# A change to a kernel

A Trainium2 kernel in raw Bass. Each change is traced through the code before it is run; then its result is given, and at the end why.

## The inputs

From the reference program:

~~~python
kernel_name = 'mk_metaformer_d1_conv_nchw256_r2_66d7ad'
_drawn_inputs = setup_inputs
def setup_inputs(seed: int=0):
    np.random.seed(seed)
    _w = jnp.asarray
    def _rec_inputs():
        import jax
        import jax.numpy as jnp
        _gk = jax.random.key(seed)
        x = -0.000125 + 0.9999 * jax.random.normal(jax.random.fold_in(_gk, 1), (32, 128, 32, 32), jnp.float32)
        return x
    x = _rec_inputs()
    def _L0_conv_setup():
        import jax, jax.numpy as jnp
        from jax import lax
        import numpy as np
        K = 3
        PAD = 1
        STRIDE = 1
        key = jax.random.key(seed)
        ks = jax.random.split(key, 6)
        b, c, h, w = (32, 128, 32, 32)
        dim = 128
        x = jax.random.normal(ks[0], (b, c, h, w), dtype=jnp.float32)
        w1 = jax.random.normal(ks[1], (dim * K * K, dim), dtype=jnp.float32) * 0.02
        b1 = jax.random.normal(ks[2], (dim * K * K,), dtype=jnp.float32) * 0.02
        w2 = jax.random.normal(ks[3], (dim * K * K, dim), dtype=jnp.float32) * 0.02
        b2 = jax.random.normal(ks[4], (dim * K * K,), dtype=jnp.float32) * 0.02
        bias = jnp.zeros((dim,), dtype=jnp.float32)
        return {'x': x, 'w1': w1, 'b1': b1, 'w2': w2, 'b2': b2, 'bias': bias}
    _L0_conv_all = _L0_conv_setup()
    _L0_conv_in = {k: v for k, v in _L0_conv_all.items() if k in ('w1', 'b1', 'w2', 'b2', 'bias')}
    del _L0_conv_all
    def _L0_ffn_setup():
        import jax, jax.numpy as jnp
        import numpy as np
        TOP_K = 2
        key = jax.random.key(seed)
        ks = jax.random.split(key, 4)
        B, L, D, H, E = (8, 2048, 128, 512, 8)
        s = 0.02
        return {'x': jax.random.normal(ks[0], (B, L, D), jnp.float32), 'Wg': jax.random.normal(ks[1], (D, E), jnp.float32) * s, 'bg': jnp.zeros((E,), jnp.float32), 'W1': jax.random.normal(ks[2], (E, D, H), jnp.float32) * s, 'b1': jnp.zeros((E, H), jnp.float32), 'W2': jax.random.normal(ks[3], (E, H, D), jnp.float32) * s, 'b2': jnp.zeros((E, D), jnp.float32)}
    _L0_ffn_all = _L0_ffn_setup()
    _L0_ffn_in = {k: v for k, v in _L0_ffn_all.items() if k in ('Wg', 'bg', 'W1', 'b1', 'W2', 'b2')}
    del _L0_ffn_all
    return {'x': x, 'L0_conv_w1': _L0_conv_in['w1'], 'L0_conv_b1': _L0_conv_in['b1'], 'L0_conv_w2': _L0_conv_in['w2'], 'L0_conv_b2': _L0_conv_in['b2'], 'L0_conv_bias': _L0_conv_in['bias'], 'L0_ffn_Wg': _L0_ffn_in['Wg'], 'L0_ffn_bg': _L0_ffn_in['bg'], 'L0_ffn_W1': _L0_ffn_in['W1'], 'L0_ffn_b1': _L0_ffn_in['b1'], 'L0_ffn_W2': _L0_ffn_in['W2'], 'L0_ffn_b2': _L0_ffn_in['b2']}
def setup_inputs(seed=0):
    import zlib
    import numpy as np
    out = dict(_drawn_inputs(seed))
    spreads = {'L0_conv_bias': (0.0, 0.33),
     'L0_ffn_bg': (0.0, 0.741),
     'L0_ffn_b1': (0.0, 0.8),
     'L0_ffn_b2': (0.0, 0.467)}
    factors = {'L0_ffn_Wg': 3.31, 'L0_ffn_W1': 6.1, 'L0_ffn_W2': 5.562}
    for name, (base, spread) in spreads.items():
        noise = np.random.default_rng([zlib.crc32(name.encode()), seed]).standard_normal(out[name].shape)
        drawn = base * np.exp(spread * noise) if base else spread * noise
        out[name] = jnp.asarray(drawn.astype(out[name].dtype))
    for name, factor in factors.items():
        out[name] = (out[name] * factor).astype(out[name].dtype)
    return out
~~~

## The kernel

This version passes the check below. Parts that the changes do not touch are left out, as marked.

~~~python
from contextlib import ExitStack
import concourse.bass as bass
from concourse import mybir
ALU = mybir.AluOpType
ACT = mybir.ActivationFunctionType
AX_X = mybir.AxisListType.X
F32 = mybir.dt.float32
F16 = mybir.dt.float16
BF16 = mybir.dt.bfloat16
I32 = mybir.dt.int32
U32 = mybir.dt.uint32
P = 128
# ... lines 13 to 19 left out
class Chain:
    def __init__(self, eng, sem, per_round):
        self.eng, self.sem, self.per_round, self.base, self.n = eng, sem, per_round, 0, 0
    def begin(self, n):
        self.base, self.n = n * self.per_round, 0
    def begin_at(self, base):
        self.base, self.n = base, 0
    def mark(self, ins):
        self.n += 1
        ins.then_inc(self.sem, 1)
    def wait(self):
        self.eng.wait_ge(self.sem, self.base + self.n)
    def link(self, ins):
        self.mark(ins)
        self.wait()
    def end(self):
        assert self.n == self.per_round, (self.n, self.per_round)
def conv_moe_block(nc, x, conv_w1, conv_b1, conv_w2, conv_b2, conv_bias, Wg, bg, W1, b1, W2, b2, out):
    NIMG, C, HH, WW = x.shape
    PIX = HH * WW
    NBLK = PIX // P
    NTOK = NIMG * PIX
    E, D, H = W1.shape
# ... lines 43 to 45 left out
    assert C == P and D == P and NBLK * P == PIX
    NU, NB2 = NIMG // 2, 2 * NBLK
# ... lines 48 to 56 left out
    NPAIR = E * (E - 1) // 2
# ... lines 58 to 61 left out
    NREG = max(NUP, NPAIR - NUP)
    T = 2 * P
    TB = T // P
    CAP = NTOK + 2 * T
    OFF = [a * (2 * E - a - 1) // 2 for a in range(E - 1)]
    NT = (NTOK + NPAIR * (T - 1)) // T
    NT_COLS = -(-NT // P)
    KS = 32
    QF = (NIMG // 2) * KS
# ... lines 71 to 74 left out
    assert NT + QF < JUMP
    assert 4 * NBLK == KS and KS >= NPAIR and PIX == 4 * QTR
    RW = D + 5
    W_LO, W_HI, ID, NMR, RSTD = range(D, D + 5)
    O_1H, O_1L, O_2, O_B2 = 0, H, 2 * H, 4 * H
    EW = 4 * H + D
    RING = 12
# ... lines 82 to 87 stand in the diff
    x_v = x.rearrange("n c h w -> n c (h w)")
    out_v = out.rearrange("n c h w -> n c (h w)")
    row = lambda v, n: v.rearrange("(a n) -> a n", a=1)
    with ExitStack() as ctx:
        def sb(name, shape, dt=F32, held=ctx):
            return held.enter_context(nc.sbuf_tensor(name, shape, dt))
        def psum(name, cols):
            return ctx.enter_context(nc.psum_tensor(name, [P, cols], F32))
        def sem(name):
            return ctx.enter_context(nc.semaphore(name))
# ... lines 98 to 100 left out
        ident = sb("ident", [P, P])
# ... lines 102 to 107 left out
        pair_base = sb("pair_base", [P, NPAIR])
        tile_no = sb("tile_no", [P, NT_COLS])
        pad_rows = sb("pad_rows", [P, TB, RW])
# ... lines 111 to 119 left out
        b2st = sb("b2st", [P, E * D])
        b2_e = wall_e[:, :, O_B2:EW]
        b2low = sb("b2low", [P, E * D], F16)
# ... lines 123 to 130 left out
        psA = psum("psA", 1024)
# ... lines 132 to 135 left out
        R_CNT, R_TAP = NB2 * NPAIR, (NB2 + 1) * NPAIR
        assert R_TAP + 4 * TAPS <= 512 and NB2 * G <= 512
        psVar, psConv = psV[:, 0:HALF], psV[:, HALF:2 * HALF]
        s_load = sem("weights_loaded")
        s_stage = sem("stage_loaded")
        s_const = sem("constants_made")
        s_ones, s_centre = sem("ones_made"), sem("centre_w_made")
        s_high2 = sem("w2_high")
        s_b2, s_b1 = sem("b2_loaded"), sem("b1_negated")
        s_high, s_low = sem("weights_high"), sem("weights_low")
        s_shift = sem("w1_centred")
        s_setup_pe = sem("setup_products")
        s_setup_act, s_setup_low = sem("setup_act"), sem("setup_low")
        pool16_ready = sem("pool16_ready")
        s_setup_dve = sem("setup_dve")
        x_in = [sem(f"x_in{j}") for j in range(4)]
        xc_ready, sq_ready, var_ready, ln_ready, sd_ready = map(sem, ("xc_ready", "sq_ready", "var_ready", "ln_ready", "sd_ready"))
        l_ready, sum_ready = sem("l_ready"), sem("sum_ready")
        tap_ready, z_ready, ez_ready, taps_ready, diag_ready, conv_ready = map(
            sem, ("tap_ready", "z_ready", "ez_ready", "taps_ready", "diag_ready", "conv_ready"))
        cv_ready, x_used, x1_ready = map(sem, ("cv_ready", "x_used", "x1_ready"))
        tok_ready, stat_ready, ssq_ready, tln_ready, rstd_ready, kept = map(
            sem, ("tok_ready", "stat_ready", "ssq_ready", "tln_ready", "rstd_ready", "kept"))
        lg_ready, gap_ready, e2_ready, pairs_ready, rank_ready, idx_ready = map(
            sem, ("lg_ready", "gap_ready", "e2_ready", "pairs_ready", "rank_ready", "idx_ready"))
        rank_read, routed_ready = sem("rank_read"), sem("routed_ready")
        rows_out = [sem(f"rows_out{j}") for j in range(5)]
        ch_tap, ch_win, ch4, chb = map(sem, ("dve_tap_logits", "dve_window", "dve_s4", "dve_b"))
        tab_ready, tab_turned, tab_in, padded, need_ready = map(sem, ("tab_ready", "tab_turned", "tab_in", "padded", "need_ready"))
        row_in = [sem(f"row_in{r}") for r in range(RING)]
        y_out = [sem(f"y_out{r}") for r in range(RING)]
        xn_done, row_seen = sem("xn_done"), sem("row_seen")
        xT_ready, xh_done, xl_done, h_ready, g_done, hi_dve, hi_act, lo_done, y_ready, ya_done, yt_done = map(
            sem, ("xT_ready", "xh_done", "xl_done", "h_ready", "g_done", "hi_dve", "hi_act", "lo_done", "y_ready",
                  "ya_done", "yt_done"))
        ye_in = [sem(f"ye_in{j}") for j in range(4)]
        yT_ready, o_ready = sem("yT_ready"), sem("o_ready")
        o_out = [sem(f"o_out{j}") for j in range(4)]
        yq_in = [sem(f"yq_in{c}") for c in range(4)]
        oq_out = [sem(f"oq_out{c}") for c in range(4)]
        oq_done = sem("oq_done")
# ... lines 177 to 183 left out
        rstd, nmr = ([sb(f"{n}{p}", [P, NB2]) for p in range(2)] for n in ("rstd", "nmr"))
        lg, lg2, eq, sc, m1h, m2h, mh = (sb(n, [P, NB2, E]) for n in ("lg", "lg2", "eq", "sc", "m1h", "m2h", "mh"))
        m1, m2, s1, s2, gap, den, wa, flag, idf = (sb(n, [P, NB2]) for n in ("m1", "m2", "s1", "s2", "gap", "den", "wa", "flag", "idf"))
        gaps, e2 = (sb(n, [P, NB2, 2]) for n in ("gaps", "e2"))
        pairs = sb("pairs", [P, NB2, NPAIR], BF16)
        by2, by4, by8, by16 = (sb(f"pairs_by{n}", [P, NB2 // n, NPAIR], BF16) for n in (2, 4, 8, 16))
        pos = sb("pos", [P, NB2, NPAIR])
        hist = sb("hist", [P, (NU + 1) * NPAIR])
        idx = [sb(f"idx{p}", [P, NB2], I32) for p in range(3)]
        zero28 = sb("zero28", [P, NPAIR])
        cw_flat = cw[:, :, :].rearrange("p a k -> p (a k)")
        up_to, new, tend, jump = (cw_flat[:, a:a + n] for a, n in ((0, QF + KS), (QF + KS, QF), (2 * QF + KS, QF), (3 * QF + KS, QF)))
        base_i = sb("base_i", [P, NPAIR], I32)
        tp, tst, trow, ta, tb_, tt1, down_, tq, over = (sb(n, [P, NT_COLS]) for n in ("tp", "tst", "trow", "ta", "tb", "tt1", "grows_down", "queue_at", "over"))
        tq_i = sb("tq_i", [P, NT_COLS], I32)
        past = sb("past", [P, NT_COLS, E - 2])
        off_k, off_step = sb("off_k", [P, E - 2]), sb("off_step", [P, E - 2])
        tab = sb("tab", [1, NT_COLS * P], I32)
        need = sb("need", [1, 2], I32)
        tab_off = sb("tab_off", [1, NT_COLS * P * 2], I32)
        phase_a = ExitStack()
        xb = [sb(f"xb{j}", [P, PIX], held=phase_a) for j in range(4)]
        sq = sb("sq", [P, PIX], held=phase_a)
        lnv = sb("lnv", [P, PIX], held=phase_a)
        sd = sb("sd", [P, PIX], held=phase_a)
        seen, spare = lnv[:, 0:NU * NPAIR], lnv[:, QF:QF + NU * NPAIR].bitcast(I32)
        sel = lnv[:, QF:2 * QF]
        lp = [sb(f"lp{j}", [P, PH, PW], held=phase_a) for j in range(4)]
        x1 = [sb(f"x1_{j}", [P, PIX], held=phase_a) for j in range(4)]
        diag = [sb(f"diag{k}", [P, len(taps_pe[k]), P], held=phase_a) for k in range(2)]
        cv = [sb(f"cv{k}", [P, PIX], held=phase_a) for k in range(2)]
        rows = [sb(f"rows{p}", [P, NB2, RW], held=phase_a) for p in range(3)]
        turn_w = sb("turn_w", [P, P + G], held=phase_a)
# ... lines 217 to 222 stand in the diff
        xh = [sb(f"xh{q}", [P, T], F16) for q in range(4)]
        xl = [sb(f"xl{q}", [P, T], F16) for q in range(4)]
        g = [sb(f"g{side}", [P, HS * T]) for side in range(2)]
        gh = [[sb(f"gh{side}{q}", [P, HS * T], F16) for q in range(2)] for side in range(2)]
        gl = [[sb(f"gl{side}{q}", [P, HS * T], F16) for q in range(2)] for side in range(2)]
        ya = [sb(f"ya{q}", [P, TB, 2 * D]) for q in range(4)]
        yt = [sb(f"yt{r}", [P, TB, D]) for r in range(RING)]
        yq = [sb(f"yq{c}", [P, 2, D]) for c in range(4)]
        oq = [sb(f"oq{c}", [P, QTR]) for c in range(4)]
        ye = [sb(f"ye{j}", [P, NBLK, D]) for j in range(4)]
# ... lines 233 to 236 left out
        spread = lambda t: t[:, :].unsqueeze(2).broadcast_to([P, NB2, E])
        per_blk = lambda t, n: t[:, :].unsqueeze(1).broadcast_to([P, NB2, n])
        FIRST, LAST = 6, NU - 2
        class Step:
# ... lines 241 to 243 left out
            def on(self, stage):
                return not self.fixed or 0 <= 2 * self.t + self.r - (stage - 1) < NU
# ... lines 246 to 253 left out
            def last(self, stage):
                return self.fixed and 2 * self.t + self.r - (stage - 1) == NU - 1
            def row_slot(self, stage):
                return 2 if self.last(stage) else self.slot(stage)
        LAST_STEPS = [Step(s // 2, s % 2) for s in range(NU, NU + 3)]
        def run_steps(eng, step):
# ... lines 260 to 264 left out
            for s in range(LAST, NU):
# ... lines 266 to 273 left out
        shift_bank = [bank[:, half:half + H] for bank in (psA, psV, psT) for half in (0, 512)] + [psG[:, :], psR[:, :]]
        HT = HS * T // 2
        def pad(eng, k):
            if k < NUP:
                first = eng.value_load(base_i[0:1, k:k + 1], min_val=k * CAP, max_val=k * CAP + NTOK)
            elif k < NPAIR:
                top = (k - NUP + 1) * CAP - 1
                first = eng.value_load(base_i[0:1, k:k + 1], min_val=top - NTOK, max_val=top) - (T - 1)
            else:
                first = NREG * CAP
            eng.dma_start(rows_dram[bass.ds(first, T), :].rearrange("(p b) f -> p b f", b=TB), pad_rows[:, :, :]).then_inc(padded, 16)
        block = ctx.enter_context(nc.Block())
        @block.sync
        def _(sp):
            for free in oq_out:
                sp.sem_inc(free, 16)
            sp.sem_inc(oq_done, 2)
            def load(n, q):
                sp.dma_start(xb[q][:, :], x_v[n] if isinstance(n, int) else x_v[bass.ds(n, 1)].rearrange("a c m -> (a c) m")).then_inc(x_in[q], 16)
# ... lines 293 to 301 left out
            ):
                sp.dma_start(dst, src).then_inc(s_load, 16)
            for j in range(1, 4):
                load(j, j)
            sp.dma_start(stage_2, W2.rearrange("e (s p) d -> p e s d", p=P)).then_inc(s_stage, 16)
            sp.wait_ge(s_const, 1)
            b2_flat = b2.rearrange("(a e) d -> a (e d)", a=1)
            sp.dma_start(b2st[0:1, :], b2_flat).then_inc(s_b2, 16)
            sp.dma_start(b2st[32:33, :], b2_flat).then_inc(s_b2, 16)
            sp.wait_ge(s_low, 1)
            sp.dma_start(stage_1, W1.rearrange("e d h -> d e h")).then_inc(s_stage, 16)
            with sp.Fori(0, NIMG // 4 - 1, 1) as t:
                for j in range(4):
                    sp.wait_ge(x_used, 4 * t + j + 1)
                    load(4 * t + j + 4, j)
            sp.wait_ge(tab_ready, 1)
            for k in range(NPAIR // 2 + 1):
                pad(sp, k)
            sp.wait_ge(tab_in, 1)
            for j, turns in enumerate((NU // 2, NU // 2, NU // 2 - 1, NU // 2 - 1)):
                sp.wait_ge(rows_out[j], 16 * NBLK * turns)
            sp.wait_ge(need_ready, 1)
            need_rows = sp.value_load(need[0:1, 0:1], min_val=16, max_val=16 * NB2)
            need_pads = sp.value_load(need[0:1, 1:2], min_val=16, max_val=16 * (NPAIR + 1))
            def load_rows(first, r):
                sp.dma_start(rt[r][:, :, :], rows_dram[bass.ds(first, T), :].rearrange("(p b) f -> p b f", b=TB)).then_inc(row_in[r], 16)
            def load_quarter(c, n):
                sp.dma_start(yq[c][:, :, :], y_img[bass.ds(n, 1), :, 2 * c:2 * c + 2, :].rearrange("a p b d -> (a p) b d")).then_inc(yq_in[c], 16)
            def store_quarter(c, n):
                sp.dma_start(out_v[bass.ds(n, 1), :, c * QTR:(c + 1) * QTR].rearrange("a c m -> (a c) m"), oq[c][:, :]).then_inc(oq_out[c], 16)
            def load_image(n):
                j = n % 4
                sp.dma_start(ye[j][:, :, :], y_img[n]).then_inc(ye_in[j], 16)
            def turnover(j, r, t):
                if not isinstance(j, int) or j < NT:
                    first = sp.value_load(tab[0:1, j:j + 1] if isinstance(j, int) else tab[0:1, bass.ds(j, 1)], min_val=0, max_val=NREG * CAP)
                sp.wait_ge(y_out[r], 16 * TB * t)
# ... lines 339 to 342 left out
                if not isinstance(j, int) or 0 <= j - lag < NQ:
                    sp.wait_ge(oq_done, j - lag + 3)
                    store_quarter(c, n)
                c, n = (r - Q_SP) % 4, 3 * t + (r - Q_SP) // 4
                if not isinstance(j, int) or 0 <= j - Q_SP < NQ:
                    if not isinstance(j, int) or j - Q_SP >= 4:
                        sp.wait_ge(xT_ready, j - Q_SP + Q_PE)
                    load_quarter(c, n)
            for r in range(RING):
                first = sp.value_load(tab[0:1, r:r + 1], min_val=0, max_val=NREG * CAP)
# ... lines 353 to 361 stand in the diff
                    sp.wait_ge(y_out[r], 16 * TB * t)
                    load_rows(first, r)
            for j in range(Q_SP, Q_SP + RING):
                turnover(j, j % RING, j // RING)
            with sp.Fori(Q_SP // RING + 1, ROUNDS, 1) as t:
                for r in range(RING):
                    turnover(RING * t + r, r, t)
            for j in range(RING * ROUNDS, NT + RING):
                turnover(j, j % RING, j // RING)
                if j - RING == NT - 1 - NB2 // TB:
# ... lines 372 to 375 left out
            for j in range(4):
                sp.wait_ge(o_out[j], 16)
                sp.wait_ge(oq_out[j], 16 + 16 * (NQ // 4))
        @block.gpsimd
        def _(pool):
            gp = nc.gpsimd
            gp.memset(ones[:, :], 1.0)
            gp.memset(mean_w[:, :], 1.0 / C)
            gp.memset(eps_c[:, :], LN_C_EPS).then_inc(s_ones, 1)
            pool.wait_ge(s_ones, 1)
            gp.affine_select(out=ident[:, :], in_=ones[:, :], compare_op=ALU.is_equal, fill=0.0, base=0,
                             pattern=[[-1, P]], channel_multiplier=1).then_inc(s_ones, 1)
            gp.memset(b2st[:, :], 0.0).then_inc(s_const, 1)
            for j in range(4):
                gp.memset(lp[j][:, :, :], 0.0)
            gp.memset(ones_b[:, :], 1.0)
# ... lines 392 to 397 stand in the diff
            for p, pair in enumerate((0, 1, NU - 1)):
                gp.iota(rows[p][:, :, ID].rearrange("p (k b) -> p k b", k=2).bitcast(I32), [[PIX, 2], [1, NBLK]], base=(2 * pair - 4) * PIX,
                        channel_multiplier=NBLK)
            gp.memset(pad_rows[:, :, :], 0.0)
            gp.iota(desc[:, :], [[-1, E]], base=E, channel_multiplier=0, allow_small_or_imprecise_dtypes=True)
            gp.iota(tile_no[:, :], [[P, NT_COLS]], base=0, channel_multiplier=1, allow_small_or_imprecise_dtypes=True)
            gp.iota(pair_base[:, :], [[1, NPAIR]], base=0, channel_multiplier=0,
                    allow_small_or_imprecise_dtypes=True).then_inc(s_const, 1)
            pool.wait_ge(s_const, 2)
            gp.iota(pad_rows[:, :, ID].bitcast(I32), [[0, TB]], base=NTOK, channel_multiplier=1)
            gp.affine_select(out=tri[:, :], in_=ones[:, :], compare_op=ALU.is_gt, fill=0.0, base=0,
                             pattern=[[1, P]], channel_multiplier=-1).then_inc(s_const, 1)
# ... lines 410 to 414 left out
            def scatter(p):
# ... lines 416 to 420 left out
                for b in range(NB2):
                    gp.indirect_dma_start(rows_dram, bass.IndirectOffsetOnAxis(ap=idx[p][:, b:b + 1].bitcast(U32), axis=0),
                                          rows[p][:, b, :], None).then_inc(rows_out[2 * p + b // NBLK if p < 2 else 4], 16)
            with pool.Fori(0, NU // 2 - 1, 1) as t:
# ... lines 425 to 428 left out
            def normalise(j, r, t):
                q = r % 4
                pool.wait_ge(row_in[r % RING], 16 * (t + r // RING + 1))
                if not isinstance(j, int) or j >= 4:
                    pool.wait_ge(xT_ready, j - 3)
                pool.sem_inc(row_seen, 1)
                for b in range(TB):
                    last = gp.tensor_scalar(xn[q][:, b, :], rt[r % RING][:, b, 0:D], rt[r % RING][:, b, RSTD:RSTD + 1],
                                            rt[r % RING][:, b, NMR:NMR + 1], ALU.mult, ALU.add)
                last.then_inc(xn_done, 1)
            def finish(j, r):
                pool.wait_ge(ya_done, 2 * j + 2)
                gp.tensor_tensor(yt[r][:, :, :], ya[r % 4][:, :, 0:D], ya[r % 4][:, :, D:2 * D], ALU.add).then_inc(yt_done, 1)
                pool.reg_alu(tiles, tiles, 1, ALU.add)
                pool.wait_ge(s_const, 3)
                pool.wait_ge(yt_done, tiles)
# ... lines 445 to 451 stand in the diff
                finish(j, j)
            with pool.Fori(1, ROUNDS - 1, 1) as t:
                for r in range(RING):
                    normalise(RING * t + r + AHEAD, r + AHEAD, t)
                    finish(RING * t + r, r)
            for j in range(RING * (ROUNDS - 1), NT):
                if j + AHEAD < NT:
                    normalise(j + AHEAD, (j + AHEAD) % RING, (j + AHEAD) // RING)
                finish(j, j % RING)
        @block.scalar
        def _(act):
            sc_ = nc.scalar
            act.wait_ge(s_ones, 1)
            sc_.add_instruction(mybir.InstLoadActFuncSet(name=nc.get_next_instruction_name(), act_func_set_id=EXP_LN_TABLES, ins=[], outs=[]))
            def high_taps(n):
                act.wait_ge(s_setup_pe, n + 1)
                sc_.activation(cwT[:, n // 3, 3 * (n % 3):3 * (n % 3) + 3, 0, :], psT[:, (n % 2) * HALF:(n % 2) * HALF + 3 * P].rearrange("p (k c) -> p k c", c=P),
                               ACT.Copy, scale=(2 * (n // 3) - 1) * WSCALE).then_inc(s_setup_act, 1)
            def gate_bias():
                act.wait_ge(s_setup_pe, 7)
                sc_.activation(bgb[:, :], psG[:, 64:64 + E], ACT.Copy).then_inc(s_setup_act, 1)
            def high_w2(first, end):
                if first == 0:
                    act.wait_ge(s_stage, 16)
                for e in range(first, end):
                    sc_.activation(w2_e[:, e, :, 0, :], stage_2[:, e, :, :], ACT.Copy, scale=WSCALE).then_inc(s_high2, 1)
            def high_b2():
                act.wait_ge(s_b2, 32)
                sc_.activation(b2_e, b2st[:, :].rearrange("p (e d) -> p e d", e=E), ACT.Copy, scale=WSCALE).then_inc(s_high, 2)
            def square(st_, k):
# ... lines 482 to 484 left out
                sc_.activation(sq[:, :], psA[:, :], ACT.Square).then_inc(sq_ready, 1)
            def inv_std(st_, k, h):
# ... lines 487 to 489 left out
                sc_.activation(lnv[:, cols], psVar, ACT.Ln, bias=eps_c[:, :]).then_inc(ln_ready, 1)
# ... lines 491 to 493 left out
                sc_.activation(sd[:, cols], lnv[:, cols], ACT.Exp, scale=-0.5).then_inc(sd_ready, 1)
            def sum_up(st_, k):
                act.wait_ge(l_ready, st_.count(1, 2, k + 1))
                sc_.activation(img(sq), inner(2 * st_.slot(1) + k), ACT.Copy, scale=1.0 / PIX, accum_out=pooled[st_.slot(1)][:, 0, k:k + 1]).then_inc(sum_ready, 1)
            def diagonals(st_, k):
# ... lines 499 to 501 left out
                for m, tap in enumerate(taps_pe[k]):
                    last = sc_.activation(diag[k][:, m, :], ident[:, :], ACT.Copy, scale=taps[st_.slot(2)][:, tap, k:k + 1])
# ... lines 504 to 506 left out
            def take(st_, k, h):
# ... lines 508 to 510 left out
                sc_.activation(cv[k][:, h * HALF:(h + 1) * HALF], psConv, ACT.Identity, bias=conv_b[:, :], scale=1.0).then_inc(cv_ready, 1)
            def token_std(st_, k):
# ... lines 513 to 526 left out
                sc_.activation(tln[:, :], ssq[:, :], ACT.Ln, bias=eps_t[:, :], scale=1.0 / D).then_inc(tln_ready, 1)
                act.wait_ge(tln_ready, n)
                sc_.activation(rstd[st_.slot(3)][:, k * NBLK:(k + 1) * NBLK], tln[:, :], ACT.Exp, scale=-0.5).then_inc(rstd_ready, 1)
            def keep(st_, k):
                p = st_.row_slot(3)
                if not st_.fixed or (st_.turns(3) > 0 and not st_.last(3)):
                    act.wait_ge(rows_out[2 * p + k], 16 * NBLK * st_.turns(3))
# ... lines 534 to 538 left out
                sc_.activation(rows[p][:, blks, RSTD], rstd[st_.slot(3)][:, blks], ACT.Copy, scale=2.0).then_inc(kept, 1)
            def weights_of(st_):
                act.wait_ge(gap_ready, st_.count(4, 1, 1))
                sc_.activation(e2[:, :, :], gaps[:, :, :], ACT.Exp).then_inc(e2_ready, 1)
            def high_w1(first, end):
                for e in range(first, end):
                    act.wait_ge(s_shift, e + 1)
                    sc_.activation(wall_e[:, e, O_1H:O_1L], shift_bank[e], ACT.Copy, scale=WSCALE).then_inc(s_high, 1)
            def step(st_):
# ... lines 548 to 553 left out
                for k in range(2):
# ... lines 555 to 582 left out
                    if k == 1 and st_.on(1):
                        act.wait_ge(z_ready, st_.count(1, 1, 1))
                        sc_.activation(ez[:, :, :], zd[:, :, :], ACT.Exp).then_inc(ez_ready, 1)
# ... lines 586 to 611 left out
            keep(s17, 0)
            high_w1(0, 4)
            token_std(s17, 1)
            keep(s17, 1)
            high_w1(4, 5)
            weights_of(s18)
            act.wait_ge(tab_ready, 1)
# ... lines 619 to 624 stand in the diff
                    act.wait_ge(h_ready, 4 * j - 12)
                sc_.activation(xh[r % 4][:, :], psA[:, 512 * (r % 2):512 * (r % 2) + T], ACT.Copy).then_inc(xh_done, 1)
            def out_quarter(j, r):
                c, m = r % 4, j - Q_PE
                act.wait_ge(xT_ready, j + 4)
                act.wait_ge(oq_out[c], 4 * j - 4 * c - 4 * Q_PE + 16)
                sc_.activation(oq[c][:, :], psA[:, 512 * ((r + 3) % 2) + T:512 * ((r + 3) % 2) + T + QTR], ACT.Copy).then_inc(oq_done, 1)
            def gelu(j, side, r):
                q = r % 2
                for n in range(2):
# ... lines 635 to 638 left out
                    sc_.activation(g[side][:, cols], hbank[side][:, cols], ACT.Gelu, scale=1.0 / WSCALE).then_inc(g_done, 1)
                for n in range(1 - side, 2):
# ... lines 641 to 644 left out
                    sc_.activation(gh[side][q][:, cols], g[side][:, cols], ACT.Copy).then_inc(hi_act, 1)
# ... lines 646 to 675 left out
        def _(pe):
            te = nc.tensor
# ... lines 678 to 686 left out
            def gate_products():
                te.matmul(psG[:, 64:64 + E], ones[0:1, :], bgrow[:, :], start=True, stop=True)
                te.matmul(psG[:, 128:128 + E], mean_w[:, :], wg[:, :], start=True, stop=True).then_inc(s_setup_pe, 1)
# ... lines 690 to 699 left out
            def variance(st_, k, h):
# ... lines 701 to 704 left out
                te.matmul(psVar, mean_w[:, :], sq[:, h * HALF:(h + 1) * HALF], start=True, stop=True).then_inc(var_ready, 1)
# ... lines 706 to 808 left out
            def centre_w1(first, end):
                for e in range(first, end):
                    te.matmul(shift_bank[e], centre_w[:, :], stage_1[:, e, :], start=True, stop=False)
                    te.matmul(shift_bank[e], ident[0:E, e:e + 1].broadcast_to([E, P]), b1n[:, :], start=False, stop=True).then_inc(s_shift, 1)
# ... lines 813 to 833 left out
            centre_w1(4, 5)
            ranks(s18)
            centre_w1(5, 7)
            pe.wait_ge(rank_read, NU)
            centre_w1(7, E)
            pe.wait_ge(tab_ready, 2)
            pe.wait_ge(s_low, 4)
            n = NT_COLS * P
# ... lines 842 to 849 stand in the diff
                at = 2 * j
                pe.load(off[r % 4] + off[r % 4 + 1], tab_off[0:1, at:at + 4] if isinstance(j, int) else tab_off[0:1, bass.ds(at, 4)])
            def weights(r, side):
                return pe.snap(off[r % 4][side], min_val=0, max_val=(E - 1) * EW)
            def turn_rows(j, r):
                pe.wait_ge(xn_done, j + 1)
                if not isinstance(j, int) or j >= 2:
                    pe.wait_ge(xl_done, j - 1)
                    pe.wait_ge(xh_done, j - 1)
                for b in range(TB):
                    last = te.transpose(psA[:, 512 * (r % 2) + b * P:512 * (r % 2) + (b + 1) * P], xn[r % 4][:, b, :], ident[:, :])
                return last
            def turn_quarter(j, r):
                c, at = r % 4, 512 * ((r + 3) % 2) + T
# ... lines 864 to 867 left out
                for b in range(2):
                    last = te.transpose(psA[:, at + b * P:at + (b + 1) * P], yq[c][:, b, :], ident[:, :])
                return last
            def up(j, side, r):
# ... lines 872 to 874 left out
                for s in range(HS):
                    if s % 2 == 0 and (not isinstance(j, int) or j >= 1):
                        pe.wait_ge(g_done, 4 * j + 2 * side + s // 2 - 3)
                    out_ = hbank[side][:, s * T:(s + 1) * T]
                    high = wall[:, bass.ds(w + (O_1H + s * P), P)]
                    te.matmul(out_, high, xh[r % 4][:, :], start=True, stop=False)
                    te.matmul(out_, high, xl[r % 4][:, :], start=False, stop=False)
                    last = te.matmul(out_, wall[:, bass.ds(w + (O_1L + s * P), P)], xh[r % 4][:, :], start=False, stop=True)
                    if s % 2 == 1:
                        last.then_inc(h_ready, 1)
            def down(j, side, r):
# ... lines 886 to 889 left out
                for s in range(HS):
# ... lines 891 to 896 left out
                    both = wall[:, bass.ds(w + (O_2 + 2 * s * D), 2 * D)]
                    high = wall[:, bass.ds(w + (O_2 + 2 * s * D), D)]
                    for b in range(TB):
                        lhs = slice(s * T + b * P, s * T + (b + 1) * P)
                        te.matmul(bank[:, 2 * b * D:2 * (b + 1) * D], gh[side][q][:, lhs], both, start=(s == 0 and b == 0), stop=False, skip_group_check=True)
                        te.matmul(bank[:, 2 * b * D:(2 * b + 1) * D], gl[side][q][:, lhs], high, start=False, stop=False, skip_group_check=True)
                bias = wall[:, bass.ds(w + O_B2, D)]
# ... lines 904 to 948 left out
        def _(dve):
            v = nc.vector
            dve.wait_ge(s_ones, 2)
            v.tensor_tensor(centre_w[:, :], ident[:, :], mean_w[:, :], ALU.subtract).then_inc(s_centre, 1)
            def low_taps(n):
# ... lines 954 to 956 left out
                v.scalar_tensor_tensor(out=part[:, :, 1, :], in0=psT[:, (n % 2) * HALF:(n % 2) * HALF + 3 * P].rearrange("p (k c) -> p k c", c=P),
                                       scalar=(2 * (n // 3) - 1) * WSCALE, in1=part[:, :, 0, :], op0=ALU.mult, op1=ALU.subtract).then_inc(s_setup_low, 1)
            def setup():
# ... lines 960 to 964 left out
                v.tensor_scalar(pair_base[:, NUP:NPAIR], pair_base[:, NUP:NPAIR], float(CAP), float(CAP * (1 - NUP) - 1), ALU.mult, ALU.add).then_inc(s_setup_dve, 1)
                dve.wait_ge(s_setup_dve, 1)
                v.tensor_copy(hist[:, 0:NPAIR], pair_base[:, :])
            def gate_weights():
                dve.wait_ge(s_setup_act, 7)
                v.tensor_tensor(cbd[:, :], cb[:, 1, :], cb[:, 0, :], ALU.subtract)
                v.tensor_scalar(b1n[:, :], b1r[:, :], 1.0 / D, None, ALU.mult).then_inc(s_b1, 1)
# ... lines 972 to 980 left out
            def low_b2():
                dve.wait_ge(s_high, 2)
                v.scalar_tensor_tensor(out=b2low[:, :].rearrange("p (e d) -> p e d", e=E), in0=b2st[:, :].rearrange("p (e d) -> p e d", e=E), scalar=WSCALE, in1=b2_e, op0=ALU.mult, op1=ALU.subtract).then_inc(s_setup_dve, 1)
# ... lines 984 to 989 left out
            def norm(st_, k):
# ... lines 991 to 994 left out
                v.tensor_tensor_reduce(inner(j), img(psA), img(sd), 1.0, LEAST, ALU.mult, ALU.max, pooled[st_.slot(1)][:, 1, k:k + 1]).then_inc(l_ready, 1)
# ... lines 996 to 1036 left out
            def shifts(st_):
# ... lines 1038 to 1040 left out
                v.scalar_tensor_tensor(out=lg[:, :, :], in0=neg[p][:, :, 0:E], scalar=-1.0, in1=spread(rstd[p]), op0=ALU.mult, op1=ALU.mult).then_inc(lg_ready, 1)
# ... lines 1042 to 1074 left out
            def place(st_):
# ... lines 1076 to 1081 left out
                v.tensor_tensor(after, now, psR[:, R_CNT:R_CNT + NPAIR], ALU.add).then_inc(rank_read, 1)
            def own_places(st_):
                c4.mark(v.tensor_tensor(pos[:, :, :], pos[:, :, :], pairs[:, :, :], ALU.mult))
            def number(st_):
# ... lines 1086 to 1089 left out
                if not st_.fixed or (st_.turns(4) > 0 and not st_.last(4)):
                    for k in range(2):
                        dve.wait_ge(rows_out[2 * st_.slot(4) + k], 16 * NBLK * st_.turns(4))
                v.scalar_tensor_tensor(out=idx[st_.row_slot(4)][:, :], in0=idf[:, :], scalar=-1.0, in1=idf[:, :], op0=ALU.mult, op1=ALU.max).then_inc(idx_ready, 1)
            def weigh(st_):
# ... lines 1095 to 1102 left out
                v.tensor_scalar(r_[:, :, ID].bitcast(I32), r_[:, :, ID].bitcast(I32), 4 * PIX, None, ALU.add).then_inc(routed_ready, 1)
# ... lines 1104 to 1149 left out
            def low_w1(first, end):
                for e in range(first, end):
                    dve.wait_ge(s_high, 2 + e + 1)
                    v.scalar_tensor_tensor(out=wall_e[:, e, O_1L:O_2], in0=shift_bank[e], scalar=WSCALE, in1=wall_e[:, e, O_1H:O_1L], op0=ALU.mult, op1=ALU.subtract).then_inc(s_low, 1)
            cb_ = Chain(dve, chb, 0)
            def tiles_up_to(first, end):
                link = cb_.link
                n = (end - first) * NPAIR
                some, some_i = seen[:, 0:n], spare[:, 0:n]
                if first == 0:
                    link(v.memset(up_to, 0.0))
                link(v.tensor_tensor(some.rearrange("p (s k) -> p s k", k=NPAIR), hist[:, (first + 1) * NPAIR:(end + 1) * NPAIR].rearrange("p (s k) -> p s k", k=NPAIR),
                                     pair_base[:, :].unsqueeze(1).broadcast_to([P, end - first, NPAIR]), ALU.subtract))
                link(v.scalar_tensor_tensor(out=some, in0=some, scalar=-1.0, in1=some, op0=ALU.mult, op1=ALU.max))
                link(v.tensor_scalar(some, some, float(T - 1), None, ALU.add))
# ... lines 1165 to 1180 stand in the diff
            second_choice(s16)
            window(s16, 3, 1, 0, N_DVE)
            place(s16)
            own_places(s16)
            number(s16)
            weigh(s16)
            add_image(s16, 0)
            window(s16, 2, 0, 0, N_DVE - 1)
            shifts(s16)
            first_choice(s17)
            second_choice(s17)
            add_image(s16, 1)
            window(s17, 3, 1, 0, 1)
            place(s17)
            own_places(s17)
            number(s17)
# ... lines 1197 to 1203 stand in the diff
            second_choice(s18)
            place(s18)
            own_places(s18)
            number(s18)
            weigh(s18)
            link = cb_.link
            dve.wait_ge(idx_ready, NU)
            v.tensor_copy(base_i[:, :], hist[:, NU * NPAIR:(NU + 1) * NPAIR]).then_inc(tab_ready, 1)
            tiles_up_to(NU - 1, NU)
            link(v.tensor_tensor(new, up_to[:, KS:KS + QF], up_to[:, 0:QF], ALU.subtract))
            link(v.scalar_tensor_tensor(out=jump, in0=up_to[:, 1:1 + QF], scalar=float(JUMP), in1=up_to[:, KS:KS + QF], op0=ALU.add, op1=ALU.subtract))
            link(v.tensor_tensor_scan(tend, new, zero28[:, 0:1].broadcast_to([P, QF]), 0.0, ALU.add, ALU.add))
            for c in range(NT_COLS):
                link(v.scalar_tensor_tensor(out=sel, in0=tend, scalar=tile_no[:, c:c + 1], in1=jump, op0=ALU.is_le, op1=ALU.mult))
                link(v.tensor_reduce(tst[:, c:c + 1], sel, AX_X, ALU.add))
            link(v.tensor_scalar(tq[:, :], tst[:, :], float(JUMP // 2), None, ALU.add))
            link(v.tensor_copy(tq_i[:, :], tq[:, :]))
            link(v.tensor_scalar(tq_i[:, :], tq_i[:, :], JUMP.bit_length() - 1, None, ALU.arith_shift_right))
            link(v.tensor_copy(tq[:, :], tq_i[:, :]))
            link(v.tensor_scalar(tq_i[:, :], tq_i[:, :], KS - 1, None, ALU.bitwise_and))
            link(v.scalar_tensor_tensor(out=tst[:, :], in0=tq[:, :], scalar=float(-JUMP), in1=tst[:, :], op0=ALU.mult, op1=ALU.add))
            link(v.tensor_copy(tp[:, :], tq_i[:, :]))
            link(v.tensor_scalar(over[:, :], tq[:, :], float(QF), float(NREG * CAP // T), ALU.is_ge, ALU.mult))
# ... lines 1227 to 1232 stand in the diff
            link(v.scalar_tensor_tensor(out=trow[:, :], in0=down_[:, :], scalar=float((CAP - T - NUP * CAP) // T), in1=trow[:, :], op0=ALU.mult, op1=ALU.add))
            link(v.tensor_tensor(trow[:, :], trow[:, :], over[:, :], ALU.max))
            link(v.tensor_scalar(trow[:, :], trow[:, :], float(NREG * CAP // T), None, ALU.min))
            starts = lambda t: t[:, :].unsqueeze(1).broadcast_to([P, NT_COLS, E - 2])
            link(v.tensor_tensor(past[:, :, :], tp[:, :].unsqueeze(2).broadcast_to([P, NT_COLS, E - 2]), starts(off_k), ALU.is_ge))
            link(v.tensor_reduce(ta[:, :], past[:, :, :], AX_X, ALU.add))
            link(v.tensor_tensor(past[:, :, :], past[:, :, :], starts(off_step), ALU.mult))
            link(v.tensor_reduce(tb_[:, :], past[:, :, :], AX_X, ALU.add))
            link(v.tensor_tensor(tb_[:, :], tb_[:, :], tp[:, :], ALU.add))
            v.tensor_scalar(tb_[:, :], tb_[:, :], 1.0, float(E - 1), ALU.add, ALU.min).then_inc(tab_ready, 1)
            low_w1(4, 5)
            dve.wait_ge(tab_turned, 1)
            n = NT_COLS * P
            v.tensor_scalar(tab[:, :], psA[0:1, 0:n], float(T), None, ALU.mult)
# ... lines 1247 to 1252 stand in the diff
                v.tensor_tensor(xl[r % 4][:, :], psA[:, 512 * (r % 2):512 * (r % 2) + T], xh[r % 4][:, :], ALU.subtract).then_inc(xl_done, 1)
            def split(j, side, r):
                q = r % 2
                if not isinstance(j, int) or j >= 2:
                    dve.wait_ge(y_ready, 2 * j + side - 3)
                for n in range(2):
                    cols = slice(n * HT, (n + 1) * HT)
# ... lines 1260 to 1266 left out
            def combine(j, side, r):
# ... lines 1268 to 1273 left out
                for b in range(TB):
                    bank = ybank[side][:, 2 * b * D:2 * (b + 1) * D]
                    if side == 0:
                        last = v.scalar_tensor_tensor(out=ya[q][:, b, :].rearrange("p (n d) -> p n d", n=2), in0=bank.rearrange("p (n d) -> p n d", n=2),
                                                      scalar=rt[slot][:, b, W_LO:W_LO + 1],
                                                      in1=rt[slot][:, b:b + 1, 0:D].broadcast_to([P, 2, D]), op0=ALU.mult, op1=ALU.add)
                    else:
                        last = v.scalar_tensor_tensor(out=ya[q][:, b, :], in0=bank, scalar=rt[slot][:, b, W_HI:W_HI + 1], in1=ya[q][:, b, :],
                                                      op0=ALU.mult, op1=ALU.add)
# ... lines 1283 to 1328 left out
~~~

## The check

Each version is built for the chip and then run in the instruction-level simulator with its race detector on. The run must end, and the outputs must be finite and agree with the reference within bounds. A version can fail by a data race, a semaphore race, a deadlock, NaN or inf, wrong values, a read of memory that it has not written, or a refusal by the build. The simulator fills memory that was never written with NaN and refuses most reads of bytes that still belong to an earlier tile. The race detector takes semaphore waits and drains, with what follows from them, as order. Queue order serves between TensorE's matmuls and transposes, except in the row-tile case below; on another engine it does not order a compute instruction's write after an earlier compute instruction's read, whatever the distance. It also counts as data races, when nothing orders them, two engines on one PSUM bank and 32-partition quadrant, reads included; two matmuls from different row tiles of one tiling mode into one bank and quadrant; and two Pool instructions in which different Q7 cores both read or both write the same 16 partitions, the cores being counted from each operand's start partition. A wait on an engine's compute instruction covers its earlier compute instructions. Most reads of SBUF or PSUM bytes last written under another tensor's name are refused, padding included.

## Change 1, to the kernel above

~~~diff
--- before.py
+++ after.py
@@ -82,6 +82,7 @@
     ROUNDS = NT // RING
     BODY = 4
     AHEAD = 5
+    EARLY = 4
     assert RING % BODY == 0 and BODY % 4 == 0 and ROUNDS > 2
     rows_dram = nc.dram_tensor("rows_by_pair", [NREG * CAP + T, RW], F32).ap()
     y_dram = nc.dram_tensor("token_out", [NTOK, D], F32).ap()
@@ -217,6 +218,7 @@
         wgc = turn_w[:, P:P + G]
         neg = [sb(f"neg{p}", [P, NB2, G], held=phase_a) for p in range(2)]
         fit, fits = sb("fit", [P, NPAIR], held=phase_a), sb("fits", [P, 1], held=phase_a)
+        list_no = sb("list_no", [P, NPAIR], held=phase_a)
         phase_a.close()
         rt = [sb(f"rt{r}", [P, TB, RW]) for r in range(RING)]
         xn = [sb(f"xn{q}", [P, TB, D]) for q in range(4)]
@@ -353,9 +355,10 @@
                 if r == 0:
                     sp.wait_ge(rows_out[4], need_rows)
                     sp.wait_ge(padded, need_pads)
+                if r == EARLY:
+                    sp.wait_ge(rows_out[4], 16 * NB2)
+                    sp.wait_ge(padded, 16 * (NPAIR + 1))
                 load_rows(first, r)
-            sp.wait_ge(rows_out[4], 16 * NB2)
-            sp.wait_ge(padded, 16 * (NPAIR + 1))
             with sp.Fori(1, Q_SP // RING, 1) as t:
                 for r in range(RING):
                     first = sp.value_load(tab[0:1, bass.ds(RING * t + r, 1)], min_val=0, max_val=NREG * CAP)
@@ -392,6 +395,7 @@
             gp.memset(eps_t[:, :], LN_T_EPS)
             gp.memset(bias_sel[:, :], 0.0)
             gp.memset(zero28[:, :], 0.0)
+            gp.iota(list_no[:, :], [[1, NPAIR]], base=0, channel_multiplier=0, allow_small_or_imprecise_dtypes=True)
             for s in range(1, E - 1):
                 gp.memset(off_k[:, s - 1:s], float(OFF[s]))
                 gp.memset(off_step[:, s - 1:s], float(1 - OFF[s] + OFF[s - 1]))
@@ -445,7 +449,9 @@
                 for b in range(TB):
                     gp.indirect_dma_start(y_dram, bass.IndirectOffsetOnAxis(ap=rt[r][:, b, ID:ID + 1].bitcast(U32), axis=0),
                                           yt[r][:, b, :], None, bounds_check=NTOK - 1, oob_is_err=False).then_inc(y_out[r], 16)
-            for j in range(AHEAD):
+            pool.wait_ge(xn_done, EARLY)
+            pool.sem_inc(row_seen, EARLY)
+            for j in range(EARLY, AHEAD):
                 normalise(j, j, 0)
             for j in range(RING):
                 normalise(j + AHEAD, j + AHEAD, 0)
@@ -619,6 +625,11 @@
             for k in range(NPAIR // 2 + 1, NPAIR + 1):
                 pad(act, k)
             high_w1(5, E)
+            for j in range(EARLY):
+                act.wait_ge(row_in[j], 16)
+                for b in range(TB):
+                    last = sc_.activation(xn[j][:, b, :], rt[j][:, b, 0:D], ACT.Identity, bias=rt[j][:, b, NMR:NMR + 1], scale=rt[j][:, b, RSTD:RSTD + 1])
+                last.then_inc(xn_done, 1)
             def high(j, r):
                 act.wait_ge(xT_ready, j + 1)
                 if not isinstance(j, int) or j >= 4:
@@ -842,8 +853,10 @@
             for at, col in ((psA[0:1, 0:n], trow), (psA[0:1, HALF:HALF + n], ta), (psA[0:1, HALF + n:HALF + 2 * n], tb_)):
                 for c in range(NT_COLS):
                     last = te.matmul(at[:, c * P:(c + 1) * P], col[:, c:c + 1], ident[:, :], start=True, stop=True)
+            last = te.matmul(psA[0:1, n:n + P], fits[:, :], ident[:, :], start=True, stop=True)
             last.then_inc(tab_turned, 1)
             pe.wait_ge(tab_in, 1)
+            pe.wait_ge(need_ready, 1)
             pe.wait_ge(s_low, 2 + E)
             off = [[pe.alloc_register(f"off{q}{side}") for side in range(2)] for q in range(4)]
             def experts(j, r):
@@ -1165,16 +1178,19 @@
                 link(v.tensor_copy(some_i, some))
                 link(v.tensor_scalar(some_i, some_i, T.bit_length() - 1, None, ALU.arith_shift_right))
                 link(v.tensor_copy(up_to[:, KS * (first + 1):KS * (end + 1)].rearrange("p (s k) -> p s k", k=KS)[:, :, 0:NPAIR], some_i.rearrange("p (s k) -> p s k", k=NPAIR)))
-            def first_tiles():
+            def whole_tiles():
                 link = cb_.link
-                begun, whole = seen[:, 0:NPAIR], seen[:, (NU - 2) * NPAIR:(NU - 1) * NPAIR]
-                link(v.tensor_scalar(fit[:, :], whole, float(2 * T - 1), None, ALU.is_ge))
-                link(v.scalar_tensor_tensor(out=fit[:, :], in0=begun, scalar=float(T), in1=fit[:, :], op0=ALU.is_ge, op1=ALU.mult))
-                link(v.scalar_tensor_tensor(out=fit[:, :], in0=begun, scalar=float(2 * T - 1), in1=fit[:, :], op0=ALU.is_le, op1=ALU.mult))
+                whole = seen[:, (NU - 2) * NPAIR:(NU - 1) * NPAIR]
+                link(v.scalar_tensor_tensor(out=fit[:, :], in0=list_no[:, :], scalar=tp[:, 0:1], in1=whole, op0=ALU.is_equal, op1=ALU.mult))
                 link(v.tensor_reduce(fits[:, :], fit[:, :], AX_X, ALU.add))
-                link(v.tensor_scalar(fits[:, :], fits[:, :], float(NPAIR), None, ALU.is_ge))
-                v.tensor_scalar(need[:, 0:1], fits[0:1, :], float(16 - 16 * NB2), float(16 * NB2), ALU.mult, ALU.add)
-                v.tensor_scalar(need[:, 1:2], fits[0:1, :], float(-16 * NPAIR), float(16 * (NPAIR + 1)), ALU.mult, ALU.add).then_inc(need_ready, 1)
+                link(v.tensor_scalar(fit[:, 0:1], tt1[:, 0:1], float(T), float(2 * T - 1), ALU.mult, ALU.add))
+                link(v.tensor_tensor(fits[:, :], fits[:, :], fit[:, 0:1], ALU.is_ge))
+            def needs():
+                link = cb_.link
+                link(v.tensor_reduce(fit[0:1, 0:1], psA[0:1, NT_COLS * P:NT_COLS * P + EARLY], AX_X, ALU.add))
+                link(v.tensor_scalar(fit[0:1, 1:2], fit[0:1, 0:1], float(EARLY), None, ALU.is_ge))
+                v.tensor_scalar(need[:, 0:1], fit[0:1, 1:2], float(16 - 16 * NB2), float(16 * NB2), ALU.mult, ALU.add)
+                v.tensor_scalar(need[:, 1:2], fit[0:1, 1:2], float(-16 * NPAIR), float(16 * (NPAIR + 1)), ALU.mult, ALU.add).then_inc(need_ready, 1)
             run_steps(dve, step)
             s16, s17, s18 = LAST_STEPS
             first_choice(s16)
@@ -1197,7 +1213,6 @@
             weigh(s17)
             window(s17, 3, 1, 1, N_DVE)
             tiles_up_to(0, NU - 1)
-            first_tiles()
             low_w1(0, 4)
             shifts(s17)
             first_choice(s18)
@@ -1227,6 +1242,7 @@
             link(v.tensor_scalar(trow[:, :], tp[:, :], float(CAP // T), None, ALU.mult))
             link(v.tensor_tensor(tt1[:, :], tile_no[:, :], tst[:, :], ALU.add))
             link(v.tensor_tensor(trow[:, :], trow[:, :], tt1[:, :], ALU.add))
+            whole_tiles()
             link(v.tensor_scalar(down_[:, :], tp[:, :], float(NUP), None, ALU.is_ge))
             link(v.tensor_tensor(tt1[:, :], tt1[:, :], down_[:, :], ALU.mult))
             link(v.scalar_tensor_tensor(out=trow[:, :], in0=tt1[:, :], scalar=-2.0, in1=trow[:, :], op0=ALU.mult, op1=ALU.add))
@@ -1247,6 +1263,7 @@
             for side in range(2):
                 last = v.tensor_scalar(tab_off[:, :].rearrange("a (n s) -> a n s", s=2)[:, :, side], psA[0:1, HALF + side * n:HALF + (side + 1) * n], float(EW), None, ALU.mult)
             last.then_inc(tab_in, 1)
+            needs()
             low_w1(5, E)
             def low(j, r):
                 dve.wait_ge(xh_done, j + 1)
~~~

### Trace

1. The diff, hunk by hunk.
 - `EARLY = 4`: a new constant.
 - `list_no`: `[P, NPAIR]`, allocated in phase_a, +112 bytes per partition.
 - SP: loads 0..3 follow the register-valued waits. The full waits on `rows_out[4]` and `padded` move in front of load 4.
 - Pool setup: an iota into `list_no`.
 - Pool main: normalise 0..3 is replaced by `wait_ge(xn_done, EARLY)` and `sem_inc(row_seen, EARLY)`.
 - ACT: four tiles, `rt[j]` to `xn[j]`, with `xn_done` increments.
 - PE: one more matmul into `psA[0:1, n:n+P]`, and a wait on `need_ready`.
 - DVE: `first_tiles` becomes `whole_tiles` plus `needs`, with new call places.

2. Sizes. NIMG=32 and PIX=1024, so NBLK=8, NU=16, NB2=16. E=8 gives NPAIR=28. T=256, so NT = (32768+28*255)//256 = 155 and NT_COLS=2. QF=512. Here n=256. The growth is 112 bytes inside a scope that is closed and reused.

3. Who writes `list_no`? The iota stands before the `pair_base` iota, which increments `s_const`. The DVE setup scales `pair_base`. Its own wait is in left-out lines, but the `pair_base` write it consumes is later on Pool than the `list_no` write. A wait on that instruction covers earlier ones. The values are 0..27 on each partition.

4. Does `whole` survive until its later read? It is `seen[:, 392:420]`, in `lnv`. `tiles_up_to(0, 15)` writes `seen[:, 0:420]` as |hist-base|+255. In `lnv`, `tiles_up_to(15, 16)` writes only `seen[:, 0:28]` and `spare` in columns 512:540. `sel` covers 512:1024, and `tend` and `jump` lie in `cw`. The old `begun` would have been destroyed by that call, but it is no longer read. The last `lnv` writer on ACT is `inv_std`, a stage-1 action that is over. The bytes remain under the name `lnv`.

5. Is the condition right? `tt1 = tile_no + tst` is the tile's index within its list: `trow` adds it to `tp*CAP/T`. `whole_tiles` stands before `tt1` is multiplied by `down_`, so it reads the unmodified index. Row k equal to `tp` selects count+255. The test is count+255 >= 256*tt1+511, that is count >= 256*(tt1+1). For index 0 it asks for 256 rows, for index 1 it asks for 512. `whole` is `hist` block 15, the count after pairs 0..14. Only pair 15 scatters under `rows_out[4]`. SP waits 8, 8, 7 and 7 turns on the other four semaphores, which covers pairs 0..14. A tile that fits therefore holds only landed rows.

6. Can a pad or a last-pair scatter touch such a tile? Pads begin at the final count, not below count 15. The last pair's rows also lie at or after count 15. Lists with k >= NUP grow down from the top, and the same count applies. Passing pads already run beside pair-15 scatters, at distinct rows. No overlap follows.

7. The DVE chain in `whole_tiles`. Every instruction is linked. `fit[:, 0:1]` is overwritten after the reduce that read `fit` is waited on. The in-place compare of `fits` is elementwise. `tab_ready` reaches 2 later on DVE, and PE waits for 2 before reading `fits`.

8. The new matmul. lhsT is `fits [128,1]` and rhs is `ident [128,128]`, so the output is [1,128] at `psA` columns 256:384, in bank 0 with the `trow` row (0:256). `start=True` clears bits and not data by the Trainium skill's PSUM page, and no group there is open, so columns 0:256 survive. The `ta` and `tb_` rows are in bank 1. Shift banks 0 and 1 also use `psA`. PE waits `s_low` 4 first, which covers DVE's reads and, through `s_high`, ACT's. The `tab_turned` increment is on the new last matmul, and TensorE completes matmuls in order by the skill.

9. `needs` sums `psA[0:1, 256:260]`, which is `fits` for tiles 0..3, and tests >= 4. All four give rows 16 and pads 16; otherwise 256 and 464. These match the `value_load` limits (16..256 and 16..464). Both `need` writes precede the increment's completion. Could PE overwrite `psA` while DVE still reads it? `turn_rows` follows `pe.wait_ge(need_ready, 1)`, which closes that.

10. Overlay of phase_a. `rt` takes its bytes once SP has passed `need_ready`, after DVE's last use of `fit`. PE's read of `fits` precedes `tab_turned`. About 12.8 KB of `rt` lies over the four `xb` (16 KB). `xn` lies over the end of `xb` and the start of `sq`. The rows still being scattered from `rows[2]` are far later in the scope, beyond `lp`, `x1`, `diag` and `cv`. The `oe` buffers that reach them are written at the tail. No live overlap is seen.

11. ACT tiles. `act.wait_ge(row_in[j], 16)` precedes the reads. Identity computes scale*x+bias with [P,1] pointers, equal to Pool's mult and add with RSTD and NMR. The operands are fp32 in SBUF, and the skill says identity is a filler in every table set. The increment on the b=1 instruction covers b=0.

12. Counts of `xn_done`: ACT gives 1..4. Pool adds the fifth only after waiting for 4, so each PE wait j+1 is met one way. Pool tile 4 writes `xn[0]` after `xT_ready` 1, that is after PE read ACT's tile 0. `row_seen` goes 0 to 4 after ACT has seen all four loads, then 5 as before. Tiles 5, 6 and so on follow from `j + AHEAD`. Reloading `rt[0]` waits `y_out[0]`, which lies behind the tile's whole chain, ACT's read included.

13. Is there a cycle? DVE signals `need_ready` before `low_w1(5,E)`. ACT issues its pads and `high_w1(5,E)` before waiting for `row_in`. For loads 0..3 SP needs DVE's signals, the scatters of pairs 0..14, and `need_rows` and `need_pads` on `rows_out[4]` and `padded`, at most what load 4 needs. For load 4 it needs all 29 pads and 16 last scatters, all issued before ACT or Pool blocks. PE's `s_low` 10 needs `high_w1`, which is already past. In the middle, tile 12 waits `row_in[0]` >= 32 as before; the last tile, 154, is untouched. No cycle.

14. When all four fit, the waits of 16 stand on semaphores with several DMAs in flight, so 16 does not name one DMA. The old code has the same register waits, but whether its inputs ever chose 16 cannot be told: it required all 28 lists to qualify, which is stricter. Does any access rely on 16? Tiles 0..3 need none of those DMAs by steps 5 and 6, and load 4 waits for the full 256 and 464. A detector objecting to the wait value alone is the remaining risk.

15. Weighing. No certain fault was found. The riskiest new access is load 0..3 from `rows_dram` beside the last scatters, closed by `fits >= fit[:, 0:1]` on the count after 15 pairs. The next is the `psA` read in `needs`, closed by PE's `need_ready` wait. The forecast is a pass, with the partial-count waits of step 14 as the main doubt.

Verdict before the run: it passes the check (chance of passing: 74 in 100).

### Result

The version failed with a semaphore race.

~~~text
SemaphoreRace: SP (I-371) waits for semaphore $154 rows_out4 >= 16, which can be met by Pool (I-1913) (incremented it to 16) and also by Pool (I-1958) (incremented it to 256): on hardware the wait may pass after either.
~~~

## Trying a fix

Step 14 found it: the wait of 16 is `need_rows`, 256 is `16 * NB2`, and I-1913 and I-1958 are the first and last counted scatters. `need_pads` has the same slip. The repair completes one DMA per semaphore before the others are issued.

~~~diff
--- before.py
+++ after.py
@@ -320,4 +320,6 @@
             for k in range(NPAIR // 2 + 1):
                 pad(sp, k)
+                if k == 0:
+                    sp.wait_ge(padded, 16)
             sp.wait_ge(tab_in, 1)
             for j, turns in enumerate((NU // 2, NU // 2, NU // 2 - 1, NU // 2 - 1)):
@@ -426,4 +428,6 @@
                     gp.indirect_dma_start(rows_dram, bass.IndirectOffsetOnAxis(ap=idx[p][:, b:b + 1].bitcast(U32), axis=0),
                                           rows[p][:, b, :], None).then_inc(rows_out[2 * p + b // NBLK if p < 2 else 4], 16)
+                    if p == 2 and b == 0:
+                        pool.wait_ge(rows_out[4], 16)
             with pool.Fori(0, NU // 2 - 1, 1) as t:
                 for p in range(2):
@@ -623,4 +627,5 @@
             weights_of(s18)
             act.wait_ge(tab_ready, 1)
+            act.wait_ge(padded, 16)
             for k in range(NPAIR // 2 + 1, NPAIR + 1):
                 pad(act, k)
~~~

Each wait for 16 now counts one known DMA, and the increments left out are ordered after it: on Pool for `rows_out[4]`, on SP and ACT for `padded`. Final counts stay 256 and 464. ACT's new wait needs only SP's pad 0, which needs no ACT pad, so no cycle arises. Hidden faults in loads 0..3, now run beside the last scatters, remain the chief risk. Chance of passing: 81 in 100.

The patched version passed the check.

The run confirms that the reported wait is no longer ambiguous; the patched version was not run on a chip. For the check the patch cures the fault and keeps the early loads. It adds order that no load needs by steps 5 and 6: the other last scatters wait for the first, and the other pads for pad 0. The message names `rows_out[4]` alone, and the `padded` hunks were not tested alone. That `p == 2` means only the last pair rests partly on left-out calls of `scatter`.

## Why change 1 failed

The rule, as the checker's tools apply it: an increment that a wait did not count is safe when it is ordered after the wait or after the increments counted. The scatters and pads that followed the first had neither order. Before the change, the test over all 28 lists likely kept both waits at their full counts (not run), which leave no increment uncounted.

The Trainium skill's DMA page says that a shared semaphore's partial count does not show which bytes have landed. Here no load needs that knowledge.

On a chip. Only the checker objects to this; by the code and the pages no harm to the result on a chip follows (not run).

The trace in hindsight. Step 14 reached the right lines: "16 does not name one DMA". It then asked whether any access relies on 16, which is the chip's question, while the check also fails a wait like this one, whose uncounted increments could meet it in place of the counted ones and are ordered after neither the wait nor the counted ones. Step 15 kept this as the main doubt and still forecast a pass.

Step 14 also noted that the old test was stricter, but did not conclude that the change makes 16 easier to reach: the new test asks only about tiles 0 to 3. Step 9 worked out 16 and 256 and compared them with the `value_load` limits alone. Setting the 16 beside the sixteen `.then_inc(..., 16)` of the last scatters, with no wait between them, would have shown that the check fails whenever the inputs choose 16, as the message shows they did. The data arguments of steps 5 and 6 support the view that the loads are safe.

To carry over. When a wait counts only part of a semaphore's increments, by a constant or by a register, check each value it can take against every increment of that semaphore. Increments beyond that value that could meet the wait in place of the counted ones need an order after the wait or after the counted ones, even if no data depends on it.
